# A change to a kernel

A Trainium2 kernel in raw Bass. Each change is traced through the code before it is run; then its result is given, and at the end why.

## The inputs

From the reference program:

~~~python
kernel_name = 'mk_recurrent_d1_jaxref_r8_6560c7'
~~~

The reference program's inputs, by name, type and shape:

~~~text
L0_attn_x: float32 [8, 512, 128]
L0_attn_Wq: float32 [8, 128, 128]
L0_attn_bq: float32 [8, 128]
L0_attn_Wk: float32 [8, 128, 128]
L0_attn_bk: float32 [8, 128]
L0_attn_Wv: float32 [8, 128, 128]
L0_attn_bv: float32 [8, 128]
L0_attn_Wo: float32 [8, 128, 128]
L0_attn_bo: float32 [8, 128]
L0_attn_g1: float32 [8, 128]
L0_attn_be1: float32 [8, 128]
L0_attn_g2: float32 [8, 128]
L0_attn_be2: float32 [8, 128]
L0_attn_W1: float32 [8, 128, 512]
L0_attn_c1: float32 [8, 512]
L0_attn_W2: float32 [8, 512, 128]
L0_attn_c2: float32 [8, 128]
L0_attn_gf: float32 [128]
L0_attn_bef: float32 [128]
L0_ffn_ln_g: float32 [128]
L0_ffn_ln_b: float32 [128]
L0_ffn_bn_g: float32 [128]
L0_ffn_bn_b: float32 [128]
L0_ffn_bn_mean: float32 [128]
L0_ffn_bn_var: float32 [128]
L0_ffn_Wr: float32 [128, 8]
L0_ffn_br: float32 [8]
L0_ffn_W_down: float32 [8, 128, 64]
L0_ffn_b_down: float32 [8, 64]
L0_ffn_W_up: float32 [8, 64, 128]
L0_ffn_b_up: float32 [8, 128]
~~~

## The kernel

This version passes the check below. Parts that the changes do not touch are left out, as marked.

~~~python
import concourse.bass as bass
from concourse import mybir
from contextlib import ExitStack
P = 128
EPS = 1e-5
DEN_EPS = 1e-6
def build(nc, x, Wq, bq, Wk, bk, Wv, bv, Wo, bo, g1, be1, g2, be2, W1, c1, W2, c2, gf, bef,
          ln_g, ln_b, bn_g, bn_b, bn_mean, bn_var, Wr, br, W_down, b_down, W_up, b_up, out):
    F32 = mybir.dt.float32
    F32R = mybir.dt.float32r
    I32 = mybir.dt.int32
    ALU = mybir.AluOpType
    ACT = mybir.ActivationFunctionType
    AX = mybir.AxisListType
    SEQS, S, D = x.shape
    L = Wq.shape[0]
    F = W1.shape[2]
    FC = F // P
    DH = D // 16
    UNITS = L * SEQS
    TT = S // P
    E, _, HID = W_down.shape
# ... lines 23 to 25 left out
    with ExitStack() as ctx:
        def sb(name, shape, dt=F32):
            return ctx.enter_context(nc.sbuf_tensor(name, shape, dt))
        def ps(name, shape):
            return ctx.enter_context(nc.psum_tensor(name, shape, F32))
        def sem(name):
            return ctx.enter_context(nc.semaphore(name))
# ... lines 33 to 46 left out
        NVEC = R_C1 + FC * L
        ffn_rows = sb("ffn_rows", [8, D])
        ffn_cols = sb("ffn_cols", [P, 8])
        C_LN_G, C_LN_B, C_BN_G, C_BN_B, C_BN_MEAN, C_BN_VAR, C_GF, C_BEF = range(8)
        cols = sb("cols", [P, NVEC])
        NLV = 7 + FC
# ... lines 53 to 81 left out
        bkv1_bc = sb("bkv1_bc", [P, 2 * D])
        bo_be2 = sb("bo_be2", [P, 1])
        c2_be1 = sb("c2_be1", [P, 1])
        bq_f = sb("bq_f", [P, 2])
        cb1 = sb("cb1", [P, 1])
        c1_f = sb("c1_f", [P, FC])
        colb = sb("colb", [P, FC + 2])
        cb2 = sb("cb2", [P, 1])
        kv1 = sb("kv1", [P, TT, 2 * D + 1])
        k_min = sb("k_min", [P, TT, D])
        k_exp = sb("k_exp", [P, TT, D])
        k_phi = sb("k_phi", [P, TT, D])
        q_exp = sb("q_exp", [P, S])
        q_min = sb("q_min", [P, S])
        q_phi = sb("q_phi", [P, S])
        ksum_blk = sb("ksum_blk", [P, P])
        kv_blk = sb("kv_blk", [P, P])
        kvT_blk = sb("kvT_blk", [P, P])
        kvo = sb("kvo", [P, P])
        den = sb("den", [P, S])
        rden = sb("rden", [P, S])
        q_n = sb("q_n", [P, S])
        sq1 = sb("sq1", [P, S])
        sq1_hi = sb("sq1_hi", [P, S], F32R)
        sq1_lo = sb("sq1_lo", [P, S], F32R)
        hc2 = sb("hc2", [P, S])
        sq2 = sb("sq2", [P, S])
        sq2_hi = sb("sq2_hi", [P, S], F32R)
        sq2_lo = sb("sq2_lo", [P, S], F32R)
        lnv1 = sb("lnv1", [P, S])
        lnv2 = sb("lnv2", [P, S])
        rstd1 = sb("rstd1", [P, S])
# ... lines 114 to 118 left out
        hid = sb("hid", [P, FC, S])
        hid_hi = sb("hid_hi", [P, FC, S], F32R)
        hid_lo = sb("hid_lo", [P, FC, S], F32R)
        kv_ps = [ps(f"kv_ps{i}", [P, TT // 2, 2 * D]) for i in range(2)]
        q_ps = ps("q_ps", [P, S])
        small_ps = ps("small_ps", [P, 512])
        KV_KSUM, KVT, KVO = small_ps[:, 0:P + 1], small_ps[:, 2 * P:3 * P], small_ps[:, 3 * P:4 * P]
        BIAS, COLB = small_ps[:, 0:2 * P], small_ps[:, 2 * P:2 * P + 8]
        att_ps = ps("att_ps", [P, S])
        up_ps = [ps(f"up_ps{i}", [P, S]) for i in range(2)]
        down_ps = ps("down_ps", [P, S])
        names = """const_ready vec_in ffn_vec_in row_in cols_ps cols_ready lv_ready ffn_cols_ps ffn_cols_ready
            bn_stats stats ln_x_s r_x_ready r_x_sq v_xn_ready r_xn_ready r_f_ready
            xn xn_ps xn_hi zf zf_ps zf_fm_s bn_ln bn_rstd bn_chain logit_ps logit softmax_e gate_diag
            gate_ps gate_bc_ready routed expert_in e_down e_hid_s e_up gated
            raw_loaded sp_waited att_fold ffn_fold wqkv_split cg2_split wo_ready w1_split ffnw_split
            attb_ps ffnb_ps attb_ready cb1_ready c1_ready cb2_ready
            kvproj qproj kv_biased kmin kexp kexpm1 kphi qmin qexp qexpm1 qphi
            kv_ps ksumblk kvblk kvt_ps kvt_sb kvo_ps kvo_sb den_ps den_sb rden_s qn att_done
            sq1_s sq1hi_s sq1lo_s var1 lnv1_s rstd1_s z1_s z1hi_s z1lo_s
            up gelu hid_hi_s hid_lo_s down hc2_s sq2_s sq2hi_s sq2lo_s var2 lnv2_s rstd2_s z2_s z2hi_s state x_state
            fin_fold cbf_ps cbf_ready fin_h fin_sq_s fin_var fin_ln_s fin_rstd_s fin_z fin_y fin_out_ps
            fin_gated y_ready out_sent""".split()
        s = {n: sem(n) for n in names}
        def load_layer(sp, l):
            sp.dma_start(raw_att[:, 0, :], Wq[l]).then_inc(s["raw_loaded"], 16)
            sp.dma_start(raw_att[:, 1, :], Wk[l]).then_inc(s["raw_loaded"], 16)
            sp.dma_start(raw_att[:, 2, :], Wv[l]).then_inc(s["raw_loaded"], 16)
            sp.dma_start(raw_att[:, 3, :], Wo[l]).then_inc(s["raw_loaded"], 16)
            sp.dma_start(raw_bkv[0:1, 0:D], bk[l:l + 1, :] if isinstance(l, int) else bk[bass.ds(l, 1), :]).then_inc(s["raw_loaded"], 16)
            sp.dma_start(raw_bkv[0:1, D:2 * D], bv[l:l + 1, :] if isinstance(l, int) else bv[bass.ds(l, 1), :]).then_inc(s["raw_loaded"], 16)
            sp.dma_start(raw_w1[:, :], W1[l]).then_inc(s["raw_loaded"], 16)
            sp.dma_start(raw_w2[:, :, :], W2[l].rearrange("(j p) n -> p j n", p=P)).then_inc(s["raw_loaded"], 16)
        LOADS = 8 * 16
        ATT_STEPS, FFN_STEPS = 7, 7
# ... lines 154 to 175 left out
        def dve_split_wqkv(dve, l, wait_free):
            dve.wait_ge(s["att_fold"], l * ATT_STEPS + 6)
            if wait_free:
                dve.wait_ge(s["qproj"], l * SEQS)
                dve.wait_ge(s["kvproj"], l * SEQS * 2)
            nc.vector.tensor_copy(wqkv_hi[:, :], fold_att[:, :]).then_inc(s["wqkv_split"], 1)
            dve.wait_ge(s["wqkv_split"], l * 2 + 1)
            nc.vector.tensor_tensor(wqkv_lo[:, :], fold_att[:, :], wqkv_hi[:, :].bitcast(F32),
                                    ALU.subtract).then_inc(s["wqkv_split"], 1)
        def dve_split_cg2(dve, l, wait_free):
            dve.wait_ge(s["att_fold"], l * ATT_STEPS + 7)
            if wait_free:
                dve.wait_ge(s["att_done"], l * SEQS)
            nc.vector.tensor_copy(cg2_hi[:, :], fold_cg2[:, :]).then_inc(s["cg2_split"], 1)
            dve.wait_ge(s["cg2_split"], l * 2 + 1)
            nc.vector.tensor_tensor(cg2_lo[:, :], fold_cg2[:, :], cg2_hi[:, :].bitcast(F32),
                                    ALU.subtract).then_inc(s["cg2_split"], 1)
        def dve_fold_wo(dve, l, wait_free):
            dve.wait_ge(s["att_fold"], l * ATT_STEPS + 4)
            if wait_free:
                dve.wait_ge(s["kvo_ps"], l * SEQS)
            nc.vector.tensor_scalar(wo_c[:, :], raw_att[:, 3, :], wo_sum[:, :], None,
                                    ALU.subtract).then_inc(s["wo_ready"], 1)
        def dve_fold_att_biases(dve, l, wait_free):
            dve.wait_ge(s["attb_ps"], l + 1)
            dve.wait_ge(s["ffnb_ps"], l + 1)
            if wait_free:
                dve.wait_ge(s["cb1_ready"], l)
                dve.wait_ge(s["cb2_ready"], l)
                dve.wait_ge(s["c1_ready"], l)
                dve.wait_ge(s["qphi"], l * SEQS)
                dve.wait_ge(s["kv_biased"], l * SEQS * 2)
            nc.vector.tensor_scalar(bkv1_bc[:, 0:D], BIAS[:, 0:D], 1.0, None, ALU.add).then_inc(s["attb_ready"], 1)
# ... lines 209 to 214 left out
        def dve_fold_ffn_first(dve, l, wait_free):
# ... lines 216 to 234 left out
            nc.vector.tensor_tensor(w2_c[:, :, :], raw_w2[:, :, :],
                                    w2_sum[:, :].unsqueeze(2).to_broadcast([P, FC, D]),
                                    ALU.subtract).then_inc(s["ffn_fold"], 1)
        def dve_split_w1(dve, l, wait_free):
            dve.wait_ge(s["ffn_fold"], l * FFN_STEPS + 5)
            if wait_free:
                dve.wait_ge(s["up"], l * SEQS * FC)
            nc.vector.tensor_copy(w1_hi[:, :], fold_w1[:, :]).then_inc(s["w1_split"], 1)
            dve.wait_ge(s["w1_split"], l * 2 + 1)
            nc.vector.tensor_tensor(w1_lo[:, :], fold_w1[:, :], w1_hi[:, :].bitcast(F32),
                                    ALU.subtract).then_inc(s["w1_split"], 1)
        def dve_split_ffn(dve, l, wait_free):
            dve.wait_ge(s["ffn_fold"], l * FFN_STEPS + 7)
            if wait_free:
                dve.wait_ge(s["down"], l * SEQS)
            nc.vector.tensor_copy(cg1_hi[:, :], fold_cg1[:, :]).then_inc(s["ffnw_split"], 1)
            nc.vector.tensor_copy(w2_hi[:, :, :], w2_c[:, :, :]).then_inc(s["ffnw_split"], 1)
            dve.wait_ge(s["ffnw_split"], l * 4 + 1)
            nc.vector.tensor_tensor(cg1_lo[:, :], fold_cg1[:, :], cg1_hi[:, :].bitcast(F32),
                                    ALU.subtract).then_inc(s["ffnw_split"], 1)
            dve.wait_ge(s["ffnw_split"], l * 4 + 2)
            nc.vector.tensor_tensor(w2_lo[:, :, :], w2_c[:, :, :], w2_hi[:, :, :].bitcast(F32),
                                    ALU.subtract).then_inc(s["ffnw_split"], 1)
        def dve_fold_c1(dve, l, wait_free):
            dve.wait_ge(s["attb_ready"], l * 5 + 5)
            if wait_free:
                dve.wait_ge(s["gelu"], l * SEQS * FC)
            nc.vector.tensor_tensor(c1_f[:, :], colb[:, 1:1 + FC], lv_f[:, V_C1:V_C1 + FC],
                                    ALU.add).then_inc(s["c1_ready"], 1)
        def dve_fold_cb2(dve, l, wait_free):
            if wait_free:
                dve.wait_ge(s["hc2_s"], l * SEQS)
            nc.vector.tensor_copy(cb2[:, :], colb[:, 1 + FC:2 + FC]).then_inc(s["cb2_ready"], 1)
        def pe_fold_biases(pe, l, wait_free):
            pe.wait_ge(s["raw_loaded"], l * LOADS + LOADS)
            pe.wait_ge(s["att_fold"], l * ATT_STEPS + 5)
            if wait_free:
                pe.wait_ge(s["kvo_sb"], l * SEQS - 1)
            nc.tensor.matmul(COLB[:, 0:1], raw_att[:, 0, :], lv_a[:, V_BE2P:V_BE2P + 1], start=True, stop=True)
            nc.tensor.matmul(COLB[:, 1:2], centre[:, :], bo_be2[:, :], start=True, stop=True)
# ... lines 275 to 296 left out
        r_f = sb("r_f", [P, SEQS * TT])
        fin_zb = sb("fin_zb", [P, 2, S])
        xn_tm = fin_zb[:, :, :]
        zf_tm = hid[:, 0:2, :]
        zf_fm = gate_tm[:, :, :, :].rearrange("p b s d -> p b (s d)")
        zf_sum = sb("zf_sum", [P, SEQS])
        bn_v = sb("bn_v", [P, 2])
        z_bn = sb("z_bn", [P, SEQS])
        lg = sb("lg", [SEQS, E])
        lg_e = sb("lg_e", [SEQS, E])
        r_cols = sb("r_cols", [SEQS, 6])
        gate_d = sb("gate_d", [SEQS, SEQS])
        gate_bc = sb("gate_bc", [P, SEQS])
        CONSTS = 14
        cbf = sb("cbf", [P, 1])
        fin_sq = sb("fin_sq", [P, 2, S])
        fin_ln = sb("fin_ln", [P, S])
        fin_rstd = sb("fin_rstd", [P, 2, S])
        STATS_GROUPS = [(i, i + 2) for i in range(0, SEQS, 2)]
        def dve_stats(dve, g):
            b0, b1 = STATS_GROUPS[g]
            for b in range(b0, b1):
                if b % 2 == 0:
                    dve.wait_ge(x_in[b // 2], 16)
                for t in range(TT):
                    nc.vector.bn_stats(st[:, b * TT + t, :], x_tm[:, b, t, :]).then_inc(s["bn_stats"], 1)
            for i in range(b0 * TT, b1 * TT):
                dve.wait_ge(s["bn_stats"], i + 1)
                nc.vector.bn_aggr(mv[:, i, :], st[:, i, :]).then_inc(s["stats"], 1)
        def dve_stats_of_xn(dve, g):
            i0, i1 = STATS_GROUPS[g][0] * TT, STATS_GROUPS[g][1] * TT
            dve.wait_ge(s["r_x_ready"], g + 1)
            nc.vector.tensor_tensor(v_xn[:, i0:i1], r_x[:, i0:i1], r_x[:, i0:i1], ALU.mult).then_inc(s["r_x_sq"], 1)
            dve.wait_ge(s["r_x_sq"], g + 1)
            nc.vector.tensor_tensor(v_xn[:, i0:i1], v_xn[:, i0:i1], mv[:, i0:i1, 1], ALU.mult).then_inc(s["v_xn_ready"], 1)
        def dve_r_f(dve, g):
            i0, i1 = STATS_GROUPS[g][0] * TT, STATS_GROUPS[g][1] * TT
            dve.wait_ge(s["r_xn_ready"], g + 1)
            nc.vector.tensor_tensor(r_f[:, i0:i1], r_xn[:, i0:i1], r_x[:, i0:i1], ALU.mult).then_inc(s["r_f_ready"], 1)
        def act_rstd_x(act, g):
            i0, i1 = STATS_GROUPS[g][0] * TT, STATS_GROUPS[g][1] * TT
            act.wait_ge(s["stats"], i1)
            nc.scalar.activation(ln_x[:, i0:i1], mv[:, i0:i1, 1], ACT.Ln, bias=eps_col[:, :]).then_inc(s["ln_x_s"], 1)
            act.wait_ge(s["ln_x_s"], 2 * g + 1)
            nc.scalar.activation(r_x[:, i0:i1], ln_x[:, i0:i1], ACT.Exp, scale=-0.5).then_inc(s["r_x_ready"], 1)
            act.wait_ge(s["v_xn_ready"], g + 1)
            nc.scalar.activation(ln_x[:, i0:i1], v_xn[:, i0:i1], ACT.Ln, bias=eps_col[:, :]).then_inc(s["ln_x_s"], 1)
            act.wait_ge(s["ln_x_s"], 2 * g + 2)
            nc.scalar.activation(r_xn[:, i0:i1], ln_x[:, i0:i1], ACT.Exp, scale=-0.5).then_inc(s["r_xn_ready"], 1)
        LATE_XN = range(4, SEQS)
        def dve_xn(dve, b):
            if b >= 2:
                dve.wait_ge(s["xn_ps"], b - 1)
            for t in range(TT):
                i = b * TT + t
                nc.vector.tensor_scalar(xn_tm[:, b % 2, t * D:(t + 1) * D], x_tm[:, b, t, :], mv[:, i, 0:1],
                                        r_x[:, i:i + 1], ALU.subtract, ALU.mult).then_inc(s["xn"], 1)
        def xn_bank(b):
            return att_ps if b in LATE_XN else up_ps[0]
        def pe_xn_transpose(pe, b):
            pe.wait_ge(s["xn"], TT * (b + 1))
            if b in LATE_XN:
                pe.wait_ge(s["z1_s"], b - 3)
            elif b >= 1:
                pe.wait_ge(s["x_state"], b)
            for t in range(TT):
                last = nc.tensor.transpose(xn_bank(b)[:, t * P:(t + 1) * P], xn_tm[:, b % 2, t * D:(t + 1) * D], ident[:, :])
            last.then_inc(s["xn_ps"], 1)
        def act_xn_hi(act, b):
            act.wait_ge(s["xn_ps"], b + 1)
            nc.scalar.activation(z_hi[:, b, :], xn_bank(b)[:, :], ACT.Identity).then_inc(s["xn_hi"], 1)
        def dve_xn_lo(dve, b):
            dve.wait_ge(s["xn_hi"], b + 1)
            nc.vector.tensor_tensor(z_lo[:, b, :], xn_bank(b)[:, :], z_hi[:, b, :].bitcast(F32),
                                    ALU.subtract).then_inc(s["x_state"], 1)
        def dve_zf(dve, b):
            dve.wait_ge(s["r_f_ready"], b // 2 + 1)
            if b >= 2:
                dve.wait_ge(s["zf_ps"], b - 1)
            for t in range(TT):
                i = b * TT + t
                nc.vector.tensor_scalar(zf_tm[:, b % 2, t * D:(t + 1) * D], x_tm[:, b, t, :], mv[:, i, 0:1],
                                        r_f[:, i:i + 1], ALU.subtract, ALU.mult).then_inc(s["zf"], 1)
        def zf_bank(b):
            return up_ps[0] if b in (5, 7) else down_ps
        def pe_zf_transpose(pe, b):
            pe.wait_ge(s["zf"], TT * (b + 1))
            if b >= 1:
                pe.wait_ge(s["zf_fm_s"], b if b < 5 else b - 1)
            for t in range(TT):
                last = nc.tensor.transpose(zf_bank(b)[:, t * P:(t + 1) * P], zf_tm[:, b % 2, t * D:(t + 1) * D], ident[:, :])
            last.then_inc(s["zf_ps"], 1)
        def act_zf_fm(act, b):
            act.wait_ge(s["zf_ps"], b + 1)
            if b == 0:
                act.wait_ge(s["ffn_cols_ready"], 1)
            nc.scalar.activation(zf_fm[:, b, :], zf_bank(b)[:, :], ACT.Identity,
                                 scale=ffn_cols[:, C_LN_G:C_LN_G + 1], bias=ffn_cols[:, C_LN_B:C_LN_B + 1],
                                 accum_out=zf_sum[:, b:b + 1]).then_inc(s["zf_fm_s"], 1)
        def pe_cols(pe):
            pe.wait_ge(s["const_ready"], CONSTS)
            pe.wait_ge(s["vec_in"], 8 * 16)
            nc.tensor.transpose(small_ps[:, 0:NVEC], vec_rows[0:NVEC, :], ident[0:NVEC, 0:NVEC]).then_inc(s["cols_ps"], 1)
        def pe_ffn_cols(pe):
            pe.wait_ge(s["ffn_vec_in"], 8 * 16)
            nc.tensor.transpose(att_ps[:, 0:8], ffn_rows[:, :], ident[0:8, 0:8]).then_inc(s["ffn_cols_ps"], 1)
# ... lines 403 to 417 left out
        def act_bn_rstd(act):
            act.wait_ge(s["ffn_cols_ready"], 1)
            nc.scalar.activation(bn_v[:, 0:1], ffn_cols[:, C_BN_VAR:C_BN_VAR + 1], ACT.Ln, bias=eps_col[:, :]).then_inc(s["bn_ln"], 1)
            act.wait_ge(s["bn_ln"], 1)
            nc.scalar.activation(bn_v[:, 1:2], bn_v[:, 0:1], ACT.Exp, scale=-0.5).then_inc(s["bn_rstd"], 1)
        def dve_batch_norm(dve):
            ch = s["bn_chain"]
            dve.wait_ge(s["zf_fm_s"], SEQS)
            dve.wait_ge(s["bn_rstd"], 1)
            nc.vector.tensor_scalar(z_bn[:, :], zf_sum[:, :], 1.0 / S, None, ALU.mult).then_inc(ch, 1)
            dve.wait_ge(ch, 1)
            nc.vector.tensor_scalar(z_bn[:, :], z_bn[:, :], ffn_cols[:, C_BN_MEAN:C_BN_MEAN + 1], bn_v[:, 1:2],
                                    ALU.subtract, ALU.mult).then_inc(ch, 1)
            dve.wait_ge(ch, 2)
            nc.vector.tensor_scalar(z_bn[:, :], z_bn[:, :], ffn_cols[:, C_BN_G:C_BN_G + 1],
                                    ffn_cols[:, C_BN_B:C_BN_B + 1], ALU.mult, ALU.add).then_inc(ch, 1)
        def pe_logits(pe):
            pe.wait_ge(s["bn_chain"], 3)
            pe.wait_ge(s["row_in"], 32)
            nc.tensor.matmul(down_ps[0:SEQS, 0:E], z_bn[:, :], wr_sb[:, :], start=True, stop=True).then_inc(s["logit_ps"], 1)
        def act_softmax(act):
            act.wait_ge(s["logit"], 3)
            nc.scalar.activation(lg_e[:, :], lg[:, :], ACT.Exp, bias=r_cols[:, 0:1],
                                 accum_out=r_cols[:, 1:2]).then_inc(s["softmax_e"], 1)
        def pe_gate_bc(pe):
            pe.wait_ge(s["gate_diag"], 1)
            nc.tensor.matmul(down_ps[:, 0:SEQS], ones[0:SEQS, :], gate_d[:, :], start=True, stop=True).then_inc(s["gate_ps"], 1)
        def dve_route(dve):
            lgs = s["logit"]
            dve.wait_ge(s["logit_ps"], 1)
            nc.vector.tensor_tensor(lg[:, :], down_ps[0:SEQS, 0:E], br_bc[:, :], ALU.add).then_inc(lgs, 1)
            dve.wait_ge(lgs, 1)
            nc.vector.reduce_max(r_cols[:, 2:3], lg[:, :], AX.X).then_inc(lgs, 1)
            dve.wait_ge(lgs, 2)
            nc.vector.tensor_scalar(r_cols[:, 0:1], r_cols[:, 2:3], -1.0, None, ALU.mult).then_inc(lgs, 1)
            dve.wait_ge(s["softmax_e"], 1)
            nc.vector.reciprocal(r_cols[:, 3:4], r_cols[:, 1:2]).then_inc(lgs, 1)
            dve.wait_ge(lgs, 4)
            nc.vector.tensor_scalar(lg_e[:, :], lg_e[:, :], r_cols[:, 3:4], None, ALU.mult).then_inc(lgs, 1)
            dve.wait_ge(lgs, 5)
            nc.vector.reduce_max(r_cols[:, 4:5], lg_e[:, :], AX.X).then_inc(lgs, 1)
            dve.wait_ge(lgs, 6)
            nc.vector.tensor_scalar(gate_d[:, :], ident[0:SEQS, 0:SEQS], r_cols[:, 4:5], None, ALU.mult).then_inc(s["gate_diag"], 1)
            nc.vector.tensor_scalar(lg[:, :], lg_e[:, :], r_cols[:, 4:5], None, ALU.is_equal).then_inc(lgs, 1)
            dve.wait_ge(lgs, 7)
            nc.vector.tensor_tensor(lg[:, :], lg[:, :], expert_m8[:, :], ALU.mult).then_inc(lgs, 1)
            dve.wait_ge(lgs, 8)
            nc.vector.tensor_reduce(r_cols[:, 5:6], lg[:, :], AX.X, ALU.min).then_inc(lgs, 1)
            dve.wait_ge(lgs, 9)
            nc.vector.tensor_scalar(expert_i[:, :], r_cols[:, 5:6], float(E), None, ALU.add).then_inc(s["routed"], 1)
            dve.wait_ge(s["gate_ps"], 1)
            nc.vector.tensor_copy(gate_bc[:, :], down_ps[:, 0:SEQS]).then_inc(s["gate_bc_ready"], 1)
        def pe_expert_down(pe, b):
            if b == 0:
                pe.wait_ge(s["expert_in"], SEQS * 64)
            if b >= 2:
                pe.wait_ge(s["e_hid_s"], b - 1)
            if b == 1:
                pe.wait_ge(s["cbf_ready"], 1)
            bank = small_ps if b % 2 else q_ps
            nc.tensor.matmul(bank[0:HID, :], ew_down[:, b, :], zf_fm[:, b, :], start=True, stop=True).then_inc(s["e_down"], 1)
        def dve_expert_relu(dve, b):
            dve.wait_ge(s["e_down"], b + 1)
            if b >= 2:
                dve.wait_ge(s["e_up"], b - 1)
            bank = small_ps if b % 2 else q_ps
            nc.vector.tensor_scalar(e_hid[0:HID, b % 2, :], bank[0:HID, :], eb_down[:, b:b + 1], 0.0,
                                    ALU.add, ALU.max).then_inc(s["e_hid_s"], 1)
        def pe_expert_up(pe, b):
            pe.wait_ge(s["e_hid_s"], b + 1)
            if b >= 2:
                pe.wait_ge(s["gated"], b - 1)
            for t in range(TT):
                last = nc.tensor.matmul(kv_ps[b % 2][:, t // 2, (t % 2) * D:(t % 2 + 1) * D],
                                        e_hid[:, b % 2, t * P:(t + 1) * P], ew_up[:, b, :], start=True, stop=True)
            last.then_inc(s["e_up"], 1)
        def act_expert_silu(act, b):
            act.wait_ge(s["e_up"], b + 1)
            if b == 0:
                act.wait_ge(s["gate_bc_ready"], 1)
            nc.scalar.activation(gate_tm[:, b, :, :], kv_ps[b % 2][:, :, :], ACT.Silu,
                                 scale=gate_bc[:, b:b + 1]).then_inc(s["gated"], 1)
        def dve_final_fold_1(dve):
            dve.wait_ge(s["cg2_split"], L * 2)
            nc.vector.tensor_scalar(fold_cg2[:, :], centre[:, :], layer_vecs[:, L, V_G2P:V_G2P + 1], None,
                                    ALU.mult).then_inc(s["fin_fold"], 1)
            dve.wait_ge(s["att_done"], UNITS)
            dve.wait_ge(s["fin_fold"], 1)
            nc.vector.tensor_copy(cg2_hi[:, :], fold_cg2[:, :]).then_inc(s["fin_fold"], 1)
            dve.wait_ge(s["fin_fold"], 2)
            nc.vector.tensor_tensor(cg2_lo[:, :], fold_cg2[:, :], cg2_hi[:, :].bitcast(F32),
                                    ALU.subtract).then_inc(s["fin_fold"], 1)
        def pe_final_bias(pe):
            pe.wait_ge(s["kvo_sb"], UNITS)
            nc.tensor.matmul(COLB[:, 0:1], centre[:, :], layer_vecs[:, L, V_BE2P:V_BE2P + 1],
                             start=True, stop=True).then_inc(s["cbf_ps"], 1)
        def dve_final_bias(dve):
            dve.wait_ge(s["cbf_ps"], 1)
            nc.vector.tensor_copy(cbf[:, :], COLB[:, 0:1]).then_inc(s["cbf_ready"], 1)
# ... lines 517 to 519 left out
        def pe_final_centre(pe, w):
            pe.wait_ge(s["state"], UNITS - SEQS + w + 1)
            if w == 0:
                pe.wait_ge(s["fin_fold"], 3)
                pe.wait_ge(s["gated"], SEQS)
            if w == 2:
                pe.wait_ge(s["hc2_s"], UNITS)
            if w >= 3:
                pe.wait_ge(s["fin_z"], w - 2)
            three_pass(fin_h_ps[w % 3], cg2_hi[:, :], cg2_lo[:, :], z_hi[:, w, :], z_lo[:, w, :],
                       True, True).then_inc(s["fin_h"], 1)
        def act_final_square(act, w):
            act.wait_ge(s["fin_h"], w + 1)
            if w >= 2:
                act.wait_ge(s["fin_var"], w - 1)
            nc.scalar.activation(fin_sq[:, w % 2, :], fin_h_ps[w % 3], ACT.Square,
                                 bias=cbf[:, :]).then_inc(s["fin_sq_s"], 1)
        def pe_final_var(pe, w):
            pe.wait_ge(s["fin_sq_s"], w + 1)
            if w >= 2:
                pe.wait_ge(s["fin_ln_s"], w - 1)
            nc.tensor.matmul(fin_var_ps[w % 2][:, :], mean_f32[:, :], fin_sq[:, w % 2, :],
                             start=True, stop=True).then_inc(s["fin_var"], 1)
        def act_final_rstd(act, w):
            act.wait_ge(s["fin_var"], w + 1)
            if w >= 1:
                act.wait_ge(s["fin_rstd_s"], w)
            nc.scalar.activation(fin_ln[:, :], fin_var_ps[w % 2][:, :], ACT.Ln, bias=eps_col[:, :]).then_inc(s["fin_ln_s"], 1)
            act.wait_ge(s["fin_ln_s"], w + 1)
            if w >= 2:
                act.wait_ge(s["fin_z"], w - 1)
            nc.scalar.activation(fin_rstd[:, w % 2, :], fin_ln[:, :], ACT.Exp, scale=-0.5).then_inc(s["fin_rstd_s"], 1)
        def dve_final_z(dve, w):
            dve.wait_ge(s["fin_rstd_s"], w + 1)
            if w >= 2:
                dve.wait_ge(s["fin_out_ps"], w - 1)
            nc.vector.scalar_tensor_tensor(fin_zb[:, w % 2, :], fin_h_ps[w % 3], cbf[:, :], fin_rstd[:, w % 2, :],
                                           ALU.add, ALU.mult).then_inc(s["fin_z"], 1)
            dve.wait_ge(s["fin_z"], w + 1)
            nc.vector.tensor_scalar(fin_zb[:, w % 2, :], fin_zb[:, w % 2, :], ffn_cols[:, C_GF:C_GF + 1],
                                    ffn_cols[:, C_BEF:C_BEF + 1], ALU.mult, ALU.add).then_inc(s["fin_y"], 1)
        def pe_final_transpose(pe, w):
            pe.wait_ge(s["fin_y"], w + 1)
            if w >= 2:
                pe.wait_ge(s["fin_gated"], w - 1)
            for t in range(TT):
                last = nc.tensor.transpose(fin_out_ps[w % 2][:, t * P:(t + 1) * P],
                                           fin_zb[:, w % 2, t * P:(t + 1) * P], ident[:, :])
            last.then_inc(s["fin_out_ps"], 1)
        def dve_final_gate(dve, w):
            dve.wait_ge(s["fin_out_ps"], w + 1)
            nc.vector.tensor_tensor(gate_tm[:, w], fin_out_ps[w % 2][:, :].rearrange("p (t d) -> p t d", d=D), gate_tm[:, w],
                                    ALU.mult).then_inc(s["fin_gated"], 1)
        def pool_final_residual(pool, w):
            pool.wait_ge(s["fin_gated"], w + 1)
            nc.gpsimd.tensor_tensor(gate_tm[:, w], gate_tm[:, w], x_tm[:, w], ALU.add).then_inc(s["y_ready"], 1)
        def three_pass(dst, w_hi, w_lo, a_hi, a_lo, start, stop):
            nc.tensor.matmul(dst, w_hi, a_hi, start=start, stop=False)
            nc.tensor.matmul(dst, w_lo, a_hi, start=False, stop=False)
            return nc.tensor.matmul(dst, w_hi, a_lo, start=False, stop=stop)
        def is_unit(u):
            return not isinstance(u, int) or 0 <= u < UNITS
        def after_first(u):
            return not isinstance(u, int) or u > 0
        def p_is_not(p, n):
            return not isinstance(p, int) or p != n
        def is_layer(l):
            return not isinstance(l, int) or l < L
# ... lines 588 to 602 left out
        def pe_q(pe, u, b):
            if after_first(u):
                pe.wait_ge(s["qphi"], u)
            three_pass(q_ps[:, :], wqkv_hi[:, 0:D], wqkv_lo[:, 0:D], z_hi[:, b, :], z_lo[:, b, :],
                       True, True).then_inc(s["qproj"], 1)
        def pe_kv_ksum(pe, u, half):
            if half == 0:
                pe.wait_ge(s["kphi"], u + 1)
                if after_first(u):
                    pe.wait_ge(s["kvo_sb"], u)
            for t in (2 * half, 2 * half + 1):
                last = nc.tensor.matmul(KV_KSUM, k_phi[:, t, :], kv1[:, t, D:2 * D + 1], start=(t == 0), stop=(t == TT - 1))
            if half == 1:
                last.then_inc(s["kv_ps"], 1)
        def pe_kv_transpose(pe, u):
            pe.wait_ge(s["kvblk"], u + 1)
            nc.tensor.transpose(KVT, kv_blk[:, :], ident[:, :]).then_inc(s["kvt_ps"], 1)
        def pe_kvo_den(pe, u):
            pe.wait_ge(s["kvt_sb"], u + 1)
            nc.tensor.matmul(KVO, kvT_blk[:, :], wo_c[:, :], start=True, stop=True).then_inc(s["kvo_ps"], 1)
            pe.wait_ge(s["qphi"], u + 1)
            if is_unit(u - 1):
                pe.wait_ge(s["lnv1_s"], u)
            nc.tensor.matmul(up_ps[1][:, :], ksum_blk[:, :], q_phi[:, :], start=True, stop=True).then_inc(s["den_ps"], 1)
        def pe_att(pe, u, b):
            if isinstance(u, int) and u == 0:
                pe.wait_ge(s["ffn_cols_ready"], 1)
            if isinstance(u, int) and u + 3 in LATE_XN:
                pe.wait_ge(s["x_state"], u + 4)
            if after_first(u):
                pe.wait_ge(s["z1_s"], u)
            three_pass(att_ps[:, :], cg2_hi[:, :], cg2_lo[:, :], z_hi[:, b, :], z_lo[:, b, :], True, False)
            pe.wait_ge(s["kvo_sb"], u + 1)
            pe.wait_ge(s["qn"], u + 1)
            nc.tensor.matmul(att_ps[:, :], kvo[:, :], q_n[:, :], start=False, stop=True).then_inc(s["att_done"], 1)
        def pe_var2(pe, u):
            if is_unit(u + 1):
                pe.wait_ge(s["gelu"], (u + 2) * FC - 1)
            pe.wait_ge(s["sq2lo_s"], u + 1)
            nc.tensor.matmul(up_ps[0][:, :], mean_mat[:, :], sq2_hi[:, :], start=True, stop=False)
            nc.tensor.matmul(up_ps[0][:, :], mean_mat[:, :], sq2_lo[:, :], start=False, stop=True).then_inc(s["var2"], 1)
        def pe_var1(pe, u):
            if is_unit(u - 1):
                pe.wait_ge(s["gelu"], u * FC)
            pe.wait_ge(s["sq1lo_s"], u + 1)
            nc.tensor.matmul(up_ps[1][:, :], mean_mat[:, :], sq1_hi[:, :], start=True, stop=False)
            nc.tensor.matmul(up_ps[1][:, :], mean_mat[:, :], sq1_lo[:, :], start=False, stop=True).then_inc(s["var1"], 1)
        def pe_up(pe, u, b, chunks):
            if chunks[0] == 0:
                pe.wait_ge(s["z1lo_s"], u + 1)
                if is_unit(u + 1):
                    pe.wait_ge(s["den_sb"], u + 2)
                else:
                    pe.wait_ge(s["lnv1_s"], u + 1)
# ... lines 657 to 663 left out
        def pe_down(pe, u, b):
            if after_first(u):
                pe.wait_ge(s["hc2_s"], u)
            three_pass(down_ps[:, :], cg1_hi[:, :], cg1_lo[:, :], z1_hi[:, b % 2, :], z1_lo[:, b % 2, :], True, False)
            for j in range(FC):
                pe.wait_ge(s["hid_lo_s"], u * FC + j + 1)
                last = three_pass(down_ps[:, :], w2_hi[:, j, :], w2_lo[:, j, :], hid_hi[:, j, :], hid_lo[:, j, :],
                                  False, j == FC - 1)
            last.then_inc(s["down"], 1)
# ... lines 673 to 716 left out
        def act_gelu(act, u, chunks):
            for j in chunks:
                act.wait_ge(s["up"], u * FC + j + 1)
                if after_first(u):
                    act.wait_ge(s["hid_lo_s"], (u - 1) * FC + j + 1)
                nc.scalar.activation(hid[:, j, :], up_ps[j % 2][:, :], ACT.Gelu,
                                     bias=c1_f[:, j:j + 1]).then_inc(s["gelu"], 1)
        def act_ln_var2(act, v):
            act.wait_ge(s["var2"], v + 1)
            nc.scalar.activation(lnv2[:, :], up_ps[0][:, :], ACT.Ln, bias=eps_col[:, :]).then_inc(s["lnv2_s"], 1)
        def act_rstd2(act, v):
            act.wait_ge(s["lnv2_s"], v + 1)
            if after_first(v):
                act.wait_ge(s["z2_s"], v)
            nc.scalar.activation(rstd2[:, :], lnv2[:, :], ACT.Exp, scale=-0.5).then_inc(s["rstd2_s"], 1)
        def act_hc2(act, u):
            act.wait_ge(s["down"], u + 1)
            if after_first(u):
                act.wait_ge(s["z2_s"], u)
            nc.scalar.activation(hc2[:, :], down_ps[:, :], ACT.Identity, bias=cb2[:, :]).then_inc(s["hc2_s"], 1)
        def act_period(act, l, b, between=None):
# ... lines 738 to 747 left out
            if ln1:
                act.wait_ge(s["var1"], p)
                nc.scalar.activation(lnv1[:, :], up_ps[1][:, :], ACT.Ln, bias=eps_col[:, :]).then_inc(s["lnv1_s"], 1)
            if ln2:
                act_rstd2(act, v)
# ... lines 753 to 757 left out
            if att:
                act.wait_ge(s["den_ps"], p + 1)
                nc.scalar.activation(den[:, :], up_ps[1][:, :], ACT.Ln, bias=den_eps_col[:, :]).then_inc(s["den_sb"], 1)
                act.wait_ge(s["den_sb"], p + 1)
                if after_first(p):
                    act.wait_ge(s["qn"], p)
                nc.scalar.activation(rden[:, :], den[:, :], ACT.Exp, scale=-1.0).then_inc(s["rden_s"], 1)
            if proj:
                act.wait_ge(s["kmin"], p + 2)
# ... lines 767 to 770 left out
                if after_first(p + 1):
                    act.wait_ge(s["qphi"], p + 1)
                nc.scalar.activation(q_exp[:, :], q_min[:, :], ACT.Exp).then_inc(s["qexp"], 1)
            if att and is_unit(p - 1) and p_is_not(p, 1):
# ... lines 775 to 781 left out
            if att:
                act.wait_ge(s["att_done"], p + 1)
                if b == 0:
                    act.wait_ge(s["cb1_ready"], l + 1)
# ... lines 786 to 788 left out
        def dve_kv_bias(dve, u):
            if after_first(u):
                dve.wait_ge(s["kv_ps"], u)
            for i in range(2):
                dve.wait_ge(s["kvproj"], u * 2 + i + 1)
                nc.vector.tensor_tensor(kv1[:, 2 * i:2 * i + 2, 0:2 * D], kv_ps[i][:, :, :],
                                        bkv1_bc[:, :].unsqueeze(1).to_broadcast([P, 2, 2 * D]),
                                        ALU.add).then_inc(s["kv_biased"], 1)
        def dve_k_min(dve, u):
            if after_first(u):
                dve.wait_ge(s["kexp"], u)
            dve.wait_ge(s["kv_biased"], u * 2 + 2)
            nc.vector.tensor_scalar(k_min[:, :, :], kv1[:, :, 0:D], 1.0, None, ALU.min).then_inc(s["kmin"], 1)
        def dve_q_min(dve, u):
            dve.wait_ge(s["qproj"], u + 1)
            if after_first(u):
                dve.wait_ge(s["qexp"], u)
            nc.vector.tensor_scalar(q_min[:, :], q_ps[:, :], bq_f[:, 0:1], 0.0, ALU.add, ALU.min).then_inc(s["qmin"], 1)
        def dve_k_phi(dve, u, between=None):
            dve.wait_ge(s["kexp"], u + 1)
            nc.vector.tensor_scalar(k_exp[:, :, :], k_exp[:, :, :], -1.0, 1.0, ALU.add, ALU.add).then_inc(s["kexpm1"], 1)
            if between:
                between()
            dve.wait_ge(s["kexpm1"], u + 1)
            nc.vector.tensor_tensor(k_phi[:, :, :], k_exp[:, :, :], kv1[:, :, 0:D], ALU.max).then_inc(s["kphi"], 1)
        def dve_q_phi(dve, u):
            dve.wait_ge(s["qexp"], u + 1)
            nc.vector.tensor_scalar(q_exp[:, :], q_exp[:, :], -1.0, 1.0, ALU.add, ALU.add).then_inc(s["qexpm1"], 1)
            dve.wait_ge(s["qexpm1"], u + 1)
            if after_first(u):
                dve.wait_ge(s["qn"], u)
            nc.vector.scalar_tensor_tensor(q_phi[:, :], q_ps[:, :], bq_f[:, 1:2], q_exp[:, :],
                                           ALU.add, ALU.max).then_inc(s["qphi"], 1)
        def dve_blocks(dve, u):
            dve.wait_ge(s["kv_ps"], u + 1)
            if after_first(u):
                dve.wait_ge(s["den_ps"], u)
            nc.vector.tensor_scalar(ksum_blk[:, :], head_mask[:, :], KV_KSUM[:, D:D + 1], None, ALU.mult).then_inc(s["ksumblk"], 1)
            nc.vector.tensor_tensor(kv_blk[:, :], KV_KSUM[:, 0:D], head_mask[:, :], ALU.mult).then_inc(s["kvblk"], 1)
        def dve_hid_hi(dve, u, chunks):
            if after_first(u):
                dve.wait_ge(s["down"], u)
            for j in chunks:
                dve.wait_ge(s["gelu"], u * FC + j + 1)
                nc.vector.tensor_copy(hid_hi[:, j, :], hid[:, j, :]).then_inc(s["hid_hi_s"], 1)
        def dve_kvt(dve, u):
            dve.wait_ge(s["kvt_ps"], u + 1)
            if after_first(u):
                dve.wait_ge(s["kvo_ps"], u)
            nc.vector.tensor_copy(kvT_blk[:, :], KVT).then_inc(s["kvt_sb"], 1)
        def dve_kvo(dve, u):
            dve.wait_ge(s["kvo_ps"], u + 1)
            if after_first(u):
                dve.wait_ge(s["att_done"], u)
            nc.vector.tensor_copy(kvo[:, :], KVO).then_inc(s["kvo_sb"], 1)
        def dve_sq2_hi(dve, v):
            dve.wait_ge(s["sq2_s"], v + 1)
            if after_first(v):
                dve.wait_ge(s["var2"], v)
            nc.vector.tensor_copy(sq2_hi[:, :], sq2[:, :]).then_inc(s["sq2hi_s"], 1)
        def dve_z2(dve, v):
            dve.wait_ge(s["rstd2_s"], v + 1)
            if after_first(v):
                dve.wait_ge(s["state"], v)
            nc.vector.tensor_tensor(z2[:, :], hc2[:, :], rstd2[:, :], ALU.mult).then_inc(s["z2_s"], 1)
        def dve_z2_hi(dve, v, b):
            dve.wait_ge(s["z2_s"], v + 1)
            nc.vector.tensor_copy(z_hi[:, b, :], z2[:, :]).then_inc(s["z2hi_s"], 1)
        def dve_period(dve, l, b, early=None, between=None):
            p = l * SEQS + b
            att, ffn, ln1, ln2, proj = is_unit(p), is_unit(p - 2), is_unit(p - 1), is_unit(p - 3), is_unit(p + 1)
            u, v = p - 2, p - 3
            fold = is_layer(l + 1)
            folded = not isinstance(l, int) or 0 < l < L
            if ln2:
                dve_sq2_hi(dve, v)
            if ln1:
                dve.wait_ge(s["sq1_s"], p)
                if after_first(p - 1):
                    dve.wait_ge(s["var1"], p - 1)
                nc.vector.tensor_copy(sq1_hi[:, :], sq1[:, :]).then_inc(s["sq1hi_s"], 1)
                dve.wait_ge(s["sq1hi_s"], p)
                nc.vector.tensor_tensor(sq1_lo[:, :], sq1[:, :], sq1_hi[:, :].bitcast(F32),
                                        ALU.subtract).then_inc(s["sq1lo_s"], 1)
            if early:
                early()
            if b == 0 and folded:
                dve_split_cg2(dve, l, True)
            if b == 2 and folded:
                dve_split_ffn(dve, l, True)
# ... lines 879 to 915 left out
            if att:
                dve.wait_ge(s["rden_s"], p + 1)
                if after_first(p):
                    dve.wait_ge(s["att_done"], p)
                nc.vector.tensor_tensor(q_n[:, :], q_phi[:, :], rden[:, :], ALU.mult).then_inc(s["qn"], 1)
            if proj:
                dve_k_phi(dve, p + 1, (lambda: dve_kvo(dve, p)) if att else None)
# ... lines 923 to 937 left out
        def pool_sq2_lo(pool, v):
            pool.wait_ge(s["sq2hi_s"], v + 1)
            if after_first(v):
                pool.wait_ge(s["var2"], v)
            nc.gpsimd.tensor_tensor(sq2_lo[:, :], sq2[:, :], sq2_hi[:, :].bitcast(F32),
                                    ALU.subtract).then_inc(s["sq2lo_s"], 1)
        def pool_hid_lo(pool, u):
            if after_first(u):
                pool.wait_ge(s["down"], u)
            for j in range(FC):
                pool.wait_ge(s["hid_hi_s"], u * FC + j + 1)
                nc.gpsimd.tensor_tensor(hid_lo[:, j, :], hid[:, j, :], hid_hi[:, j, :].bitcast(F32),
                                        ALU.subtract).then_inc(s["hid_lo_s"], 1)
        def pool_z2_lo(pool, v, b):
            pool.wait_ge(s["z2hi_s"], v + 1)
            nc.gpsimd.tensor_tensor(z_lo[:, b, :], z2[:, :], z_hi[:, b, :].bitcast(F32),
                                    ALU.subtract).then_inc(s["state"], 1)
        def pool_sq2(pool, u):
            pool.wait_ge(s["hc2_s"], u + 1)
            if after_first(u):
                pool.wait_ge(s["sq2lo_s"], u)
            nc.gpsimd.tensor_tensor(sq2[:, :], hc2[:, :], hc2[:, :], ALU.mult).then_inc(s["sq2_s"], 1)
        def pool_period(pool, l, b):
            p = l * SEQS + b
            ffn, ln1, ln2 = is_unit(p - 2), is_unit(p - 1), is_unit(p - 3)
            u, v = p - 2, p - 3
            if ln2:
                pool_sq2_lo(pool, v)
            if ffn:
                pool_hid_lo(pool, u)
            if ln1:
                pool.wait_ge(s["z1hi_s"], p)
                nc.gpsimd.tensor_tensor(z1_lo[:, (b - 1) % 2, :], z1[:, :], z1_hi[:, (b - 1) % 2, :].bitcast(F32),
                                        ALU.subtract).then_inc(s["z1lo_s"], 1)
            if ln2:
                pool_z2_lo(pool, v, (b - 3) % SEQS)
            if ffn:
                pool_sq2(pool, u)
        with nc.Block() as block:
            @block.sync
            def _(sp):
                def load_x(i):
                    sp.dma_start(x_tm[:, 2 * i:2 * i + 2, :, :], x_dram[:, 2 * i:2 * i + 2]).then_inc(x_in[i], 16)
# ... lines 981 to 1021 left out
            def _(pool):
                c = s["const_ready"]
                nc.gpsimd.memset(ident[:, :], 0.0).then_inc(c, 1)
                nc.gpsimd.memset(ones[:, :], 1.0).then_inc(c, 1)
                nc.gpsimd.memset(mean_f32[:, :], 1.0 / D).then_inc(c, 1)
                nc.gpsimd.memset(eps_col[:, :], EPS).then_inc(c, 1)
                nc.gpsimd.memset(neg1_col[:, :], -1.0).then_inc(c, 1)
                nc.gpsimd.memset(den_eps_col[:, :], DEN_EPS).then_inc(c, 1)
                nc.gpsimd.iota(expert_m8[:, :], pattern=[[1, E]], base=-E, channel_multiplier=0,
                               allow_small_or_imprecise_dtypes=True).then_inc(c, 1)
# ... lines 1032 to 1037 left out
                nc.gpsimd.affine_select(out=head_mask[:, :], in_=head_mask[:, :], pattern=[[DH, D // DH], [0, DH]],
                                        compare_op=ALU.is_ge, fill=0.0, base=DH - 1, channel_multiplier=-1).then_inc(c, 1)
                nc.gpsimd.tensor_tensor(centre[:, :], ident[:, :], mean_f32[:, :], ALU.subtract).then_inc(c, 1)
                nc.gpsimd.memset(kv1[:, :, 2 * D:2 * D + 1], 1.0).then_inc(c, 1)
                nc.gpsimd.tensor_copy(mean_mat[:, :], mean_f32[:, :]).then_inc(c, 1)
                pool.wait_ge(c, 13)
                nc.gpsimd.memset(e_hid[HID:HID + 1, :, :], 1.0).then_inc(c, 1)
                for b in range(SEQS):
                    pool_period(pool, 0, b)
# ... lines 1047 to 1073 left out
                def late_transposes():
                    pe_xn_transpose(pe, 4)
                    pe_zf_transpose(pe, 4)
# ... lines 1077 to 1131 left out
                def late_copies():
                    act_xn_hi(act, 4)
                    act_zf_fm(act, 4)
                    act_rstd_x(act, 3)
# ... lines 1136 to 1170 left out
            def _(dve):
# ... lines 1172 to 1195 left out
                def stats_and_zf():
                    dve_zf(dve, 1)
                    dve_stats(dve, 2)
# ... lines 1199 to 1202 left out
                dve_xn_lo(dve, 2)
                dve_xn(dve, 3)
                dve_zf(dve, 3)
                dve_r_f(dve, 2)
                dve_xn_lo(dve, 3)
                def within_period_1():
                    dve_zf(dve, 4)
                    dve_stats(dve, 3)
                    dve_xn_lo(dve, 4)
                    dve_stats_of_xn(dve, 3)
                dve_period(dve, 0, 1, lambda: dve_xn(dve, 4), within_period_1)
                dve_zf(dve, 5)
                dve_r_f(dve, 3)
                dve_zf(dve, 6)
                dve_zf(dve, 7)
                dve_batch_norm(dve)
                dve_route(dve)
                dve_split_w1(dve, 0, False)
                dve_split_ffn(dve, 0, False)
                dve_fold_c1(dve, 0, False)
                dve_fold_cb2(dve, 0, False)
                for b in range(2, 5):
                    dve_period(dve, 0, b, lambda: dve_xn(dve, b + 3))
                    dve_xn_lo(dve, b + 3)
                for b in range(5, SEQS):
                    dve_period(dve, 0, b)
                with dve.Fori(1, L - 1) as l:
                    for b in range(SEQS):
                        dve_period(dve, l, b)
                for b in range(SEQS):
                    dve_period(dve, L - 1, b)
                dve_period(dve, L, 0, lambda: dve_final_fold_1(dve))
                last = UNITS - 1
                dve_final_bias(dve)
                dve_expert_relu(dve, 0)
                dve_expert_relu(dve, 1)
                dve_sq2_hi(dve, last - 1)
# ... lines 1240 to 1255 left out
NAMES = ("x", "Wq", "bq", "Wk", "bk", "Wv", "bv", "Wo", "bo", "g1", "be1", "g2", "be2", "W1", "c1", "W2", "c2",
         "gf", "bef")
FFN_NAMES = ("ln_g", "ln_b", "bn_g", "bn_b", "bn_mean", "bn_var", "Wr", "br", "W_down", "b_down", "W_up", "b_up")
def kernel(**inputs):
# ... lines 1260 to 1264 left out
    for name in [f"L0_attn_{n}" for n in NAMES] + [f"L0_ffn_{n}" for n in FFN_NAMES]:
        a = np.ascontiguousarray(inputs[name])
        arrays[f"in_{name}"] = a
        args.append(nc.dram_tensor(f"in_{name}", a.shape, mybir.dt.from_np(a.dtype), kind="ExternalInput").ap())
    shape = inputs["L0_attn_x"].shape
    out = nc.dram_tensor("out_y", shape, mybir.dt.float32, kind="ExternalOutput").ap()
# ... lines 1271 to 1274 left out
~~~

## The check

Each version is built for the chip and then run in the instruction-level simulator with its race detector on. The run must end, and the outputs must be finite and agree with the reference within bounds. A version can fail by a data race, a semaphore race, a deadlock, NaN or inf, wrong values, a read of memory that it has not written, or a refusal by the build. The simulator fills memory that was never written with NaN and refuses most reads of bytes that still belong to an earlier tile.

## Change 1, to the kernel above

~~~diff
--- before.py
+++ after.py
@@ -94,7 +94,11 @@
         q_exp = sb("q_exp", [P, S])
         q_min = sb("q_min", [P, S])
         q_phi = sb("q_phi", [P, S])
+        q_phi_hi = sb("q_phi_hi", [P, S], F32R)
+        q_phi_lo = sb("q_phi_lo", [P, S], F32R)
         ksum_blk = sb("ksum_blk", [P, P])
+        ksum_hi = sb("ksum_hi", [P, P], F32R)
+        ksum_lo = sb("ksum_lo", [P, P], F32R)
         kv_blk = sb("kv_blk", [P, P])
         kvT_blk = sb("kvT_blk", [P, P])
         kvo = sb("kvo", [P, P])
@@ -134,7 +138,7 @@
             raw_loaded sp_waited att_fold ffn_fold wqkv_split cg2_split wo_ready w1_split ffnw_split
             attb_ps ffnb_ps attb_ready cb1_ready c1_ready cb2_ready
             kvproj qproj kv_biased kmin kexp kexpm1 kphi qmin qexp qexpm1 qphi
-            kv_ps ksumblk kvblk kvt_ps kvt_sb kvo_ps kvo_sb den_ps den_sb rden_s qn att_done
+            kv_ps ksumblk ksum_hi_s ksum_lo_s qphi_hi_s qphi_lo_s kvblk kvt_ps kvt_sb kvo_ps kvo_sb den_ps den_sb rden_s qn att_done
             sq1_s sq1hi_s sq1lo_s var1 lnv1_s rstd1_s z1_s z1hi_s z1lo_s
             up gelu hid_hi_s hid_lo_s down hc2_s sq2_s sq2hi_s sq2lo_s var2 lnv2_s rstd2_s z2_s z2hi_s state x_state
             fin_fold cbf_ps cbf_ready fin_h fin_sq_s fin_var fin_ln_s fin_rstd_s fin_z fin_y fin_out_ps
@@ -309,9 +313,9 @@
         gate_bc = sb("gate_bc", [P, SEQS])
         CONSTS = 14
         cbf = sb("cbf", [P, 1])
-        fin_sq = sb("fin_sq", [P, 2, S])
+        fin_sq = hid[:, 0:2, :]
         fin_ln = sb("fin_ln", [P, S])
-        fin_rstd = sb("fin_rstd", [P, 2, S])
+        fin_rstd = hid[:, 2:4, :]
         STATS_GROUPS = [(i, i + 2) for i in range(0, SEQS, 2)]
         def dve_stats(dve, g):
             b0, b1 = STATS_GROUPS[g]
@@ -620,10 +624,12 @@
         def pe_kvo_den(pe, u):
             pe.wait_ge(s["kvt_sb"], u + 1)
             nc.tensor.matmul(KVO, kvT_blk[:, :], wo_c[:, :], start=True, stop=True).then_inc(s["kvo_ps"], 1)
-            pe.wait_ge(s["qphi"], u + 1)
+            pe.wait_ge(s["ksum_lo_s"], u + 1)
+            pe.wait_ge(s["qphi_lo_s"], u + 1)
             if is_unit(u - 1):
                 pe.wait_ge(s["lnv1_s"], u)
-            nc.tensor.matmul(up_ps[1][:, :], ksum_blk[:, :], q_phi[:, :], start=True, stop=True).then_inc(s["den_ps"], 1)
+            three_pass(up_ps[1][:, :], ksum_hi[:, :], ksum_lo[:, :], q_phi_hi[:, :], q_phi_lo[:, :],
+                       True, True).then_inc(s["den_ps"], 1)
         def pe_att(pe, u, b):
             if isinstance(u, int) and u == 0:
                 pe.wait_ge(s["ffn_cols_ready"], 1)
@@ -819,12 +825,19 @@
                 dve.wait_ge(s["qn"], u)
             nc.vector.scalar_tensor_tensor(q_phi[:, :], q_ps[:, :], bq_f[:, 1:2], q_exp[:, :],
                                            ALU.add, ALU.max).then_inc(s["qphi"], 1)
+        def dve_q_phi_hi(dve, u):
+            dve.wait_ge(s["qphi"], u + 1)
+            if after_first(u):
+                dve.wait_ge(s["den_ps"], u)
+            nc.vector.tensor_copy(q_phi_hi[:, :], q_phi[:, :]).then_inc(s["qphi_hi_s"], 1)
         def dve_blocks(dve, u):
             dve.wait_ge(s["kv_ps"], u + 1)
             if after_first(u):
                 dve.wait_ge(s["den_ps"], u)
             nc.vector.tensor_scalar(ksum_blk[:, :], head_mask[:, :], KV_KSUM[:, D:D + 1], None, ALU.mult).then_inc(s["ksumblk"], 1)
             nc.vector.tensor_tensor(kv_blk[:, :], KV_KSUM[:, 0:D], head_mask[:, :], ALU.mult).then_inc(s["kvblk"], 1)
+            dve.wait_ge(s["ksumblk"], u + 1)
+            nc.vector.tensor_copy(ksum_hi[:, :], ksum_blk[:, :]).then_inc(s["ksum_hi_s"], 1)
         def dve_hid_hi(dve, u, chunks):
             if after_first(u):
                 dve.wait_ge(s["down"], u)
@@ -836,6 +849,9 @@
             if after_first(u):
                 dve.wait_ge(s["kvo_ps"], u)
             nc.vector.tensor_copy(kvT_blk[:, :], KVT).then_inc(s["kvt_sb"], 1)
+            dve.wait_ge(s["ksum_hi_s"], u + 1)
+            nc.vector.tensor_tensor(ksum_lo[:, :], ksum_blk[:, :], ksum_hi[:, :].bitcast(F32),
+                                    ALU.subtract).then_inc(s["ksum_lo_s"], 1)
         def dve_kvo(dve, u):
             dve.wait_ge(s["kvo_ps"], u + 1)
             if after_first(u):
@@ -860,6 +876,8 @@
             u, v = p - 2, p - 3
             fold = is_layer(l + 1)
             folded = not isinstance(l, int) or 0 < l < L
+            if att:
+                dve_q_phi_hi(dve, p)
             if ln2:
                 dve_sq2_hi(dve, v)
             if ln1:
@@ -961,6 +979,12 @@
             p = l * SEQS + b
             ffn, ln1, ln2 = is_unit(p - 2), is_unit(p - 1), is_unit(p - 3)
             u, v = p - 2, p - 3
+            if is_unit(p):
+                pool.wait_ge(s["qphi_hi_s"], p + 1)
+                if after_first(p):
+                    pool.wait_ge(s["den_ps"], p)
+                nc.gpsimd.tensor_tensor(q_phi_lo[:, :], q_phi[:, :], q_phi_hi[:, :].bitcast(F32),
+                                        ALU.subtract).then_inc(s["qphi_lo_s"], 1)
             if ln2:
                 pool_sq2_lo(pool, v)
             if ffn:
@@ -1215,12 +1239,12 @@
                 dve_r_f(dve, 3)
                 dve_zf(dve, 6)
                 dve_zf(dve, 7)
-                dve_batch_norm(dve)
-                dve_route(dve)
                 dve_split_w1(dve, 0, False)
                 dve_split_ffn(dve, 0, False)
                 dve_fold_c1(dve, 0, False)
                 dve_fold_cb2(dve, 0, False)
+                dve_batch_norm(dve)
+                dve_route(dve)
                 for b in range(2, 5):
                     dve_period(dve, 0, b, lambda: dve_xn(dve, b + 3))
                     dve_xn_lo(dve, b + 3)
~~~

### Trace

1. The diff in order.
- New buffers: `q_phi_hi`, `q_phi_lo` [P,S] and `ksum_hi`, `ksum_lo` [P,P], all F32R.
- Four new semaphores: `ksum_hi_s`, `ksum_lo_s`, `qphi_hi_s`, `qphi_lo_s`.
- `fin_sq` and `fin_rstd` become views of `hid`, chunks 0:2 and 2:4.
- `pe_kvo_den` waits for both low parts, then runs `three_pass` into `up_ps[1]`.
- `dve_q_phi_hi` is added at the head of `dve_period` when `att` holds.
- `dve_blocks` also writes `ksum_hi`. `dve_kvt` also writes `ksum_lo`.
- `pool_period` starts with a subtract into `q_phi_lo`.
- `dve_batch_norm` and `dve_route` move behind the four layer-0 split and fold calls.

2. Space and semaphores. `kv_ps` is [P, TT//2, 2D] and the code handles t = 0..3, which fits TT = 4, D = 128, S = 512. Added bytes per partition: 2*2048 + 2*512 = 5120. Removed: 2*4096 = 8192. The net is 3072 bytes less. The name list holds about 120 semaphores after the change, against the 256 on the core, of which some are reserved. Neither limit is threatened.

3. Operands. The high parts are F32R copies and the low parts are subtracts with an F32R output and a `.bitcast(F32)` input, the form used for `sq1` and `hid`. The Pool subtract touches SBUF only. Each of the three matmuls writes [128,512] fp32, one bank. The flags are start=True, then False, then stop: one group in `up_ps[1]`. The increment is on the last matmul, and matmuls complete in program order according to the tensor engine page. The operands are legal, and the split carries more precision than a single rounded pass would.

4. Is `ksum_hi`/`ksum_lo` ordered? u=0: `dve_blocks` writes `ksum_blk`, waits `ksumblk` >= 1, writes `ksum_hi`. `dve_kvt` waits `ksum_hi_s` >= 1 and writes `ksum_lo`. PE waits `ksum_lo_s` >= 1. u=1: `dve_blocks` waits `den_ps` >= 1 before all three rewrites, and `kvt_ps` for unit 1 needs `kvblk` >= 2, so `dve_kvt(1)` comes after that. The last unit repeats with UNITS. Every reader is closed by `den_ps`, since the den matmul itself waited for `ksum_lo_s`.

5. Can `q_phi` be overwritten while Pool still reads it? `dve_q_phi(u)` waits `qn` >= u. `qn` = u needs `rden_s`, which needs `den_sb`, then `den_ps` = u, and that matmul waited `qphi_lo_s` >= u. For u=5 the Pool read of unit 4 is therefore finished. `q_phi_hi` and `q_phi_lo` are rewritten only after `den_ps` >= u. In the dynamic loop the expressions are the same, with `after_first` true. No access is left open.

6. Does the DVE head `dve_q_phi_hi(p)` wait for something later on its own queue? It needs `qphi` >= p+1. The ACT `proj` part of period p-1 issues `q_exp` for unit p, which allows `dve_q_phi(p)` in DVE period p-1. The DVE call itself is in left-out lines of `dve_period`, and unit 0's is in the left-out start. The printed lines do not place it; a placement inside period p would hang. The printed `proj` block with `dve_k_phi(dve, p + 1, ...)` fits the earlier placement, but does not prove it.

7. Can the Pool insertion close a cycle? `q_phi_lo(p)` sits behind `pool_sq2(p-3)`, which needs `hc2_s` >= p-2. In period p, DVE runs `dve_sq2_hi(p-3)` before `sq1_lo(p-1)`; the latter feeds `var1`, and ACT reads that for `lnv1` before its printed `den` activation. So `hc2(p-3)` already had to precede `lnv1` on ACT in the version before. `den(p)` comes after `lnv1_s` >= p. The new chain asks nothing later. Trip p=0 has no predecessor. Trip p=3 needs `hc2_s` >= 1, and the same ordering gives it. No cycle.

8. Moving batch norm. `dve_split_w1`, `dve_split_ffn` and `dve_fold_c1` can now signal before `zf_fm_s` reaches 8. Could the first gelu overwrite `zf_tm` in `hid`, or PE overwrite `up_ps[0]` while `act_zf_fm(7)` reads it? Formerly `w1_split` followed all of `dve_route`. If `pe_up(0)` waits for the split (its first-use wait is left out), then `pe_logits` and `pe_gate_bc` had to be ahead of it on PE, or the former version would hang. `pe_logits` waits `bn_chain` >= 3, which waits `zf_fm_s` >= 8. That in-order PE queue still protects both.

9. `down_ps` is harder. The copy `gate_bc <- down_ps[:, 0:SEQS]` now follows `ffnw_split`, where formerly it preceded it. `pe_down(0)` has no `hc2_s` wait, and its first `three_pass` writes `down_ps` before any `hid_lo_s` wait. Is the read closed elsewhere? In period 2 `pe_var1(1)` waits `sq1lo_s` >= 2, and `pe_kvo_den(2)` waits `qphi_lo_s` >= 3; the first comes from DVE period 2, the second from Pool behind `qphi_hi_s` >= 3 of DVE period 2, both after `dve_route`, and DVE is strict FIFO. If either precedes `pe_down(0)` on PE, the copy is ordered. Besides `sq1lo_s`, `pe_var1(1)` waits only for gelu FC of unit 0, while `pe_down(0)` must also wait for `hid_lo_s`, so it fits late in the period. `pe_period` is left out, so this remains a risk, not a finding.

10. Final views of `hid`. `act_final_square(0)` writes `hid[:,0]` after `fin_h` >= 1. Readers of the last unit's `hid` are `dve_hid_hi` and `pool_hid_lo`. `pe_down(last)` waits `hid_lo_s` >= UNITS*FC. If it precedes `pe_final_centre(0)` on PE, `fin_h` covers both readers. `pe_final_centre(0)` also waits `gated` >= SEQS, behind eight expert rounds, while DVE handles `dve_sq2_hi(last-1)` right after two relus, placing the last FFN early. The PE tail is left out. `fin_rstd` is written still later. The slice 2:4 needs FC >= 4; `COLB` has 8 columns for FC+3, which allows it.

11. Later trips of the view: `fin_sq[w%2]` is guarded by `fin_var` >= w-1, and `fin_rstd[w%2]` by `fin_z` >= w-1. The slots are disjoint.

12. Weighing. No printed line fails. The riskiest new access is the `gate_bc` read of `down_ps` against `pe_down(0)`, expected to be closed by `pe.wait_ge(s["sq1lo_s"], u + 1)` or the `qphi_lo_s` wait, with the `hid` reuse next, closed by `hid_lo_s` in `pe_down`. Both depend on PE order that is not printed. The forecast is a pass, with a data race as the main alternative.

Verdict before the run: it passes the check (chance of passing: 70 in 100).

### Result

The version passed the check.

## Why change 1 passed

A near version failed with a data race:

~~~text
RaceCondition: Single-core race (core 0)
READ(ksum_hi) without proper synchronization with prior op WRITE(ksum_hi) which is DVE instruction #97, but this READ is only synchronized with DVE instructions through #96.
Prior Instruction I-5019 : DVE TensorCopy wait:S[ksumblk]>=1 out=[dt.float32r@ksum_hi_set:[[128, 128], [1, 128]]] in=[dt.float32@ksum_blk_set:[[128, 128], [1, 128]]]  update:S[ksum_hi_s]++1
Current Instruction I-5022 : DVE TensorTensor out=[dt.float32r@ksum_lo_set:[[128, 128], [1, 128]]] in=[dt.float32@ksum_blk_set:[[128, 128], [1, 128]], dt.float32@ksum_hi_set:[[128, 128], [1, 128]]] op=AluOpType.subtract  update:S[ksum_lo_s]++1
~~~

From that version to this one:

~~~diff
--- before.py
+++ after.py
@@ -850,4 +850,5 @@
                 dve.wait_ge(s["kvo_ps"], u)
             nc.vector.tensor_copy(kvT_blk[:, :], KVT).then_inc(s["kvt_sb"], 1)
+            dve.wait_ge(s["ksum_hi_s"], u + 1)
             nc.vector.tensor_tensor(ksum_lo[:, :], ksum_blk[:, :], ksum_hi[:, :].bitcast(F32),
                                     ALU.subtract).then_inc(s["ksum_lo_s"], 1)
~~~

The new split of `ksum_blk` is a chain of three Vector instructions, and the near version left its last link, from `ksum_hi` to `ksum_lo`, unordered. `dve_blocks` writes `ksum_hi` with a `tensor_copy` that increments `ksum_hi_s`. `dve_kvt` then reads `ksum_hi` in the subtract that makes `ksum_lo`. Both run on the same engine, and in the near version `dve_kvt` waits only on PE's `kvt_ps` and, after the first unit, `kvo_ps`; neither covers the copy, because `kvt_ps` depends on `kvblk`, which is issued before the copy.

The line that orders the pair is `dve.wait_ge(s["ksum_hi_s"], u + 1)`. The near version lacks exactly that line, and its message names the pair: the copy, DVE instruction #97, is the write, while the subtract is synchronized only through #96. For that unit the wait asks for 1, the value the copy's `update:S[ksum_hi_s]++1` gives.

The deciding rule is in the message: queue order on the Vector engine does not order a read after a write. The Trainium skill's Vector engine page agrees that a same-engine read-after-write is not made safe by the DRAIN, though it also measured one intervening Vector operation as enough. Here the `kvT_blk` copy intervenes, so the checker is stricter than that measurement. Harm on a chip is not run.

The trace in hindsight. The forecast was right. Step 4 decided it: "`dve_kvt` waits `ksum_hi_s` >= 1 and writes `ksum_lo`" is the protecting wait, though it was not named as the riskiest access. Steps 6, 8, 9 and 10 rested on left-out lines: the placement of `dve_q_phi`, the split wait ahead of `pe_up`, the order in `pe_period` and the PE tail. The pass settles, for the simulator, the doubts on `down_ps` against `gate_bc` and on the reuse of `hid`; it does not show which lines close them.

To carry over. When a value is split into high and low parts on one engine, check that the subtract waits on the semaphore of the copy that made the high part, since waits on another engine's results may cover only earlier instructions.
